# A change to a kernel

A Trainium2 kernel in raw Bass. Each change is traced through the code before it is run; then its result is given, and at the end why.

## The inputs

From the reference program:

~~~python
kernel_name = 'mk_flamingo_gated_d2_seqx_r4_d7c4d1'
~~~

The reference program's inputs, by name, type and shape:

~~~text
x: float32 [4, 1024, 256]
ctx_768: float32 [4, 77, 192]
g_xattn: float32 [2]
g_ffn: float32 [2]
L0_xattn_Wq: float32 [256, 256]
L0_xattn_bq: float32 [256]
L0_xattn_Wk: float32 [192, 256]
L0_xattn_bk: float32 [256]
L0_xattn_Wv: float32 [192, 256]
L0_xattn_bv: float32 [256]
L0_ffn_gate_w: float32 [8, 256]
L0_ffn_w1: float32 [8, 512, 256]
L0_ffn_w2: float32 [8, 256, 512]
L0_ffn_w3: float32 [8, 512, 256]
L1_xattn_Wq: float32 [256, 1024]
L1_xattn_Wk: float32 [192, 1024]
L1_xattn_Wv: float32 [192, 1024]
L1_xattn_Wo: float32 [1024, 256]
L1_xattn_bo: float32 [256]
L1_ffn_gate_w: float32 [8, 256]
L1_ffn_w_gate: float32 [8, 1024, 256]
L1_ffn_w_up: float32 [8, 1024, 256]
L1_ffn_w_down: float32 [8, 256, 1024]
~~~

## The kernel

This version passes the check below. Parts that the changes do not touch are left out, as marked.

~~~python
from contextlib import ExitStack
import concourse.bass as bass
from concourse import mybir
F32 = mybir.dt.float32
F16 = mybir.dt.float16
BF16 = mybir.dt.bfloat16
I32 = mybir.dt.int32
U32 = mybir.dt.uint32
ALU = mybir.AluOpType
ACT = mybir.ActivationFunctionType
AX = mybir.AxisListType
P = 128
B, S, D = 4, 1024, 256
LK, DC = 77, 192
NKEY = B * LK
T = B * S // P
KD = D // P
E = 8
F0 = 512
F1 = 1024
GT = 4
NG = T // GT
# ... lines 23 to 30 left out
BR = 256
NB = BR // P
REG = B * S + BR
NTAB = (E * REG + BR) // P
# ... lines 35 to 40 stand in the diff
class Chain:
    def __init__(self, engine, sem, turn, steps):
        self.engine, self.sem, self.base, self.steps, self.n = engine, sem, turn * steps, steps, 0
    def __call__(self, ins):
        self.n += 1
        ins.then_inc(self.sem, 1)
        self.engine.wait_ge(self.sem, self.base + self.n)
    def end(self):
        assert self.n == self.steps, (self.n, self.steps)
def pipeline(e, n, depth, work, unroll=2, straight=False):
    def step(j, phase):
        for lag, fn in work:
            item = j - lag
            if isinstance(item, int) and not 0 <= item < n:
# ... lines 55 to 69 left out
    def run(g, par):
        if g > 0:
            fn(g, par)
# ... lines 73 to 79 left out
def in_order(e, steps, order, n, straight=False):
    pipeline(e, n, max(lag for _, lag in order) + 1, [(lag, steps[name]) for name, lag in order], straight=straight)
def before(item, mine, other, order, n):
    names = [name for name, _ in order]
    ahead = dict(order)[mine] - dict(order)[other] + (names.index(other) < names.index(mine))
    return least(item + ahead, n)
def program(nc, a, out, tab, n0_rows, x1_rows, n_rows):
    ctx = ExitStack()
    with ctx:
        def sb(name, shape, dt=F32, on=ctx, side=None):
            return on.enter_context(nc.sbuf_tensor(name, shape, dt, side=side))
# ... lines 91 to 94 left out
        X = sb("X", [P, T, D])
        ident = sb("ident", [P, P])
        th = sb("th", [P, 4])
        aff = sb("aff", [P, S // P // 2, 2, B, E])
# ... lines 99 to 109 stand in the diff
        wk = stage[:, 0, 1024:1536].rearrange("p (k n) -> p k n", k=2)
        wv = stage[:, 0, 1536:2048].rearrange("p (k n) -> p k n", k=2)
        wqT = stage[:, 0, 2048:2560].rearrange("p (k n) -> p k n", k=2)
# ... lines 113 to 127 left out
        Vl = sb("Vl", [LK, B, D], F16, a0)
        onesh = sb("onesh", [1, P], F16, a0)
        onesv = sb("onesv", [1, P], F16, a0)
# ... lines 131 to 141 stand in the diff
        shift = [sb(f"shift{n}", [P, 2, GT], F32, a0) for n in range(2)]
        xa = sb("xa", [P, GT, D], F32, a0)
        xc = sb("xc", [P, 2, GT, D], F32, a0)
        xth = sb("xth", [P, 2, KD, GT * P], F16, a0)
        xtl = sb("xtl", [P, 2, KD, GT * P], F16, a0)
        xto = sb("xto", [P, 2, KD, GT * P], F32, a0)
# ... lines 148 to 154 left out
        top = sb("top", [P, T, E], F32, a0)
        ix = sb("ix", [P, GT, E], U32, a0)
        ixf = sb("ixf", [P, GT, E], F32, a0)
        pick = sb("pick", [P, 2, T, E], F32, a0)
        both = sb("both", [P, GT, E], BF16, a0)
# ... lines 160 to 175 stand in the diff
        pa = ExitStack()
        psT = ps("psT", [P, KD, GT * P], F32, pa)
        psS = ps("psS", [P, 512], F32, pa)
# ... lines 179 to 183 left out
        s_x = [sem(f"s_x{g}") for g in range(NG)]
# ... lines 185 to 194 left out
        s_wl = sem("s_wl")
# ... lines 196 to 216 left out
        s_row = sem("s_row")
        s_both = sem("s_both")
        s_rk = sem("s_rk")
        s_slot = sem("s_slot")
        s_sct = [sem(f"s_sct{n}") for n in range(2)]
        s_blk = sem("s_blk")
        s_tab = sem("s_tab")
        s_n0 = [sem(f"s_n0{n}") for n in range(2)]
        s_keep = sem("s_keep")
        s_gap = sem("s_gap")
        s_gape = sem("s_gape")
        s_wt = sem("s_wt")
        HW = W0E // 2
        PE0_ORDER = [("ranks", 5), ("transpose_probs", 2), ("logits", 4), ("scores", 1), ("transposes_out", 3),
                     ("attend", 2), ("transposes_in", 0)]
# ... lines 232 to 245 stand in the diff
        zeros3 = zeros.unsqueeze(1).to_broadcast([P, DUMP // P, D])
        n0v = n0_rows[0:B * S, :].rearrange("(t p) d -> p t d", p=P)
        x1v = x1_rows[0:B * S, :].rearrange("(t p) d -> p t d", p=P)
        def attn0_sync(sp):
# ... lines 250 to 253 left out
            sp.dma_start(X[:, 0:GT, :], xv[:, 0:GT, :]).then_inc(s_x[0], 16)
# ... lines 255 to 257 left out
            for g in range(1, NG):
                sp.dma_start(X[:, GT * g:GT * g + GT, :], xv[:, GT * g:GT * g + GT, :]).then_inc(s_x[g], 16)
            def load_weights(g, par):
                if g == 0:
                    sp.wait_ge(s_setpe, 5 + B)
                wait(sp, s_wl, 2 * (g - 1))
                sp.dma_start(stage[:, par, :], a["w0"][g]).then_inc(s_ws[par], 16)
            def store_rows(g):
                tiles = slice(GT * g, GT * g + GT)
                sp.wait_ge(s_xn[1], GT * g + GT)
                sp.dma_start(n0v[:, tiles, :], xc[:, g % 2, :, :]).then_inc(s_n0[g % 2], 16)
                sp.dma_start(x1v[:, tiles, :], X[:, tiles, :]).then_inc(s_keep, 16)
            load_weights(0, 0)
            sp.wait_ge(s_pc, 10)
            sp.dma_start(tab.rearrange("(p i) c -> p (i c)", p=P), fill.rearrange("p i c -> p (i c)")).then_inc(s_tab, 16)
            for rows in (n0_rows, x1_rows):
                sp.dma_start(rows[B * S:B * S + DUMP, :].rearrange("(n p) d -> p n d", p=P), zeros3).then_inc(s_tab, 16)
            for g in range(1, E):
                load_weights(g, g % 2)
# ... lines 277 to 285 stand in the diff
            ch(pool.affine_select(out=ident[:], in_=ident[:], compare_op=ALU.not_equal, fill=1.0,
                                  base=0, pattern=[[-1, P]], channel_multiplier=1))
# ... lines 288 to 293 stand in the diff
            ch(pool.memset(tri8[:], 1.0))
            ch(pool.affine_select(out=tri8[:], in_=tri8[:], compare_op=ALU.is_ge, fill=0.0,
                                  base=0, pattern=[[1, E], [-1, E]], channel_multiplier=0))
            pool.iota(iota8[:], [[1, E]], base=0, channel_multiplier=0, allow_small_or_imprecise_dtypes=True)
            pool.iota(reg8[:], [[REG, E]], base=0, channel_multiplier=0, allow_small_or_imprecise_dtypes=True)
            ch(pool.iota(base[:], [[REG, E]], base=0, channel_multiplier=0, allow_small_or_imprecise_dtypes=True))
            ch(pool.iota(thr[:], [[0, E], [BR, B * S // BR]], base=0, channel_multiplier=0,
                         allow_small_or_imprecise_dtypes=True))
            ch(pool.iota(iotaj[:], [[1, NB0]], base=0, channel_multiplier=0, allow_small_or_imprecise_dtypes=True))
            ch.end()
            pool.iota(tokw[:, :, :, 0], [[P, T], [0, 2]], base=0, channel_multiplier=1)
            pool.iota(fill[:, :, 0], [[1, NTAB]], base=B * S, channel_multiplier=0)
            pool.memset(fill[:, :, 1], 0)
            pool.memset(zeros, 0.0).then_inc(s_pc, 1)
            def rstd_of(n):
                def run(g, par):
                    pool.wait_ge(s_mv[n], GT * g + GT)
                    wait(pool, s_xn[n], GT * (g - 1))
                    pool.tensor_scalar(rstd[n][:, par, :], mv[n][:, par, :, 1], EPS, None, ALU.add).then_inc(s_rstd[n], 1)
# ... lines 313 to 329 stand in the diff
            act.dma_start(bks[:], a["bk0"]).then_inc(s_w2, 16)
            act.dma_start(bqs[:], a["bq0"]).then_inc(s_w2, 16)
            act.dma_start(gts[:], a["gate0"]).then_inc(s_w2, 16)
            act.dma_start(th[:, 0:2], a["g_xattn"].partition_broadcast(P)).then_inc(s_w2, 16)
            act.dma_start(th[:, 2:4], a["g_ffn"].partition_broadcast(P)).then_inc(s_w2, 16)
            def normalise(n):
                def run(g, par):
# ... lines 337 to 339 left out
                    else:
                        wait(act, s_n0[par], 16 * (g // 2))
                        wait(act, s_tab, 16 * 3 if g == 1 else 0)
# ... lines 343 to 368 left out
            def high_out(g, par):
                wait(act, s_lg, g - 1)
                for k in range(KD):
                    act.wait_ge(s_xt[1], KD * g + k + 1)
                    act.activation(xto[:, par, k, :], psT[:, k, :], ACT.Copy).then_inc(s_xh[1], 1)
            def weights_high(g, par):
                act.wait_ge(s_ws[par], 16 * (g // 2) + 16)
                act.activation(Wh[:, bass.ds(g * W0E, W0E)], stage[:, par, :], ACT.Copy, scale=SW).then_inc(s_wh, 1)
# ... lines 377 to 383 left out
            def gap_exp(g, par):
                act.wait_ge(s_gap, g + 1)
                wait(act, s_wt, 4 * (g - 1))
# ... lines 387 to 395 left out
            steps = dict(high_in=high_in, high_out=high_out, exps=exps, probs_high=probs_high, weights_high=weights_high,
# ... lines 397 to 399 left out
        def attn0_tensor(pe):
# ... lines 401 to 417 left out
            def transposes(n):
                def run(g, par):
                    pe.wait_ge(s_xn[n], GT * g + GT)
                    src = xa[:, :, :] if n == 0 else xc[:, par, :, :]
                    for k in range(KD):
                        mine, other = (("transposes_in", "transposes_out"), ("transposes_out", "transposes_in"))[n]
# ... lines 424 to 476 left out
            def logits(g, par):
                pe.wait_ge(s_xh[1], KD * g + KD)
                wait(pe, s_cho, 4 * g - 2)
                for i in range(GT):
                    t = slice(i * P, (i + 1) * P)
                    for k in range(KD):
                        last = pe.matmul(psL[:, i * E:(i + 1) * E], xto[:, par, k, t], gts[:, k, :],
                                         start=(k == 0), stop=(k == KD - 1))
                last.then_inc(s_lg, 1)
            def ranks(g, par):
                pe.wait_ge(s_both, g + 1)
                wait(pe, s_row, 4 * g - 2)
# ... lines 489 to 494 left out
                last.then_inc(s_rk, 1)
            Vh2 = Vh[:, :, :].rearrange("p b d -> p (b d)")
            Vl2 = Vl[:, :, :].rearrange("p b d -> p (b d)")
# ... lines 498 to 503 stand in the diff
                    if n == 0:
                        dve.wait_ge(s_x[g], 16)
                    else:
                        dve.wait_ge(s_res, GT * g + GT)
                    rows = X[:, bass.ds(GT * g, GT), :]
                    for i in range(GT):
                        dve.bn_stats(st[n][:, i, :], rows[:, i, :]).then_inc(s_st[n], 1)
                    for i in range(GT):
                        dve.wait_ge(s_st[n], GT * g + i + 1)
                        dve.bn_aggr(mv[n][:, par, i, :], st[n][:, i, :]).then_inc(s_mv[n], 1)
                return run
            def shift_of(n):
                def run(g, par):
                    dve.wait_ge(s_rstd[n], 3 * g + 2)
                    dve.scalar_tensor_tensor(shift[n][:, par, :], mv[n][:, par, :, 0], -1.0, rstd[n][:, par, :],
                                             ALU.mult, ALU.mult).then_inc(s_rstd[n], 1)
# ... lines 520 to 529 left out
            dve.scalar_tensor_tensor(bvl[:], bvs[:], SW, bvh[:], ALU.mult, ALU.subtract).then_inc(s_cvl, 1)
            for m in range(KD):
                dve.wait_ge(s_setact, 3 + m)
                dve.scalar_tensor_tensor(Ml[:, m, :], (psS, psP)[m][:, 0:NKEY], SM, Mh[:, m, :],
                                         ALU.mult, ALU.subtract).then_inc(s_setdve, 1)
            dve.wait_ge(s_setact, 5)
            dve.scalar_tensor_tensor(c0l[:], psL[0:1, 0:NKEY], SX * SM, c0h[:], ALU.mult, ALU.subtract).then_inc(s_setdve, 1)
            def low_in(g, par):
                for k in range(KD):
                    dve.wait_ge(s_xh[0], KD * g + k + 1)
                    dve.scalar_tensor_tensor(xtl[:, par, k, :], psT[:, k, :], SX, xth[:, par, k, :],
                                             ALU.mult, ALU.subtract).then_inc(s_xl, 1)
            scores4 = psS[:, 0:GT * LK].rearrange("p (i k) -> p i k", i=GT)
            def largest(g, par):
                dve.wait_ge(s_sc, g + 1)
                dve.tensor_reduce(smax[:], scores4, AX.X, ALU.max).then_inc(s_smax, 1)
# ... lines 546 to 557 left out
            def probs_low(g, par):
                dve.wait_ge(s_pth, g + 1)
                dve.scalar_tensor_tensor(ptl[:], psP[0:LK, :], SP, pth[:], ALU.mult, ALU.subtract).then_inc(s_ptl, 1)
            def residual(g, par):
# ... lines 562 to 564 left out
                for i in range(GT):
                    dve.scalar_tensor_tensor(rows[:, i, :], psO[:, i, :], cf[:, par, i:i + 1], rows[:, i, :],
                                             ALU.mult, ALU.add).then_inc(s_res, 1)
            def weights_low(half):
                def run(g, par):
                    at = bass.ds(g * W0E + half * HW, HW)
                    dve.wait_ge(s_wh, g + 1)
                    dve.scalar_tensor_tensor(Wl[:, at], stage[:, par, half * HW:(half + 1) * HW], SW, Wh[:, at],
                                             ALU.mult, ALU.subtract).then_inc(s_wl, 1)
                return run
            def top_logits(g, par):
# ... lines 576 to 593 left out
            def chosen(g, par):
                dve.wait_ge(s_cho, 4 * g + 4)
                wait(dve, s_rk, g)
                tiles = slice(GT * g, GT * g + GT)
                dve.tensor_tensor(both[:], pick[:, 0, tiles, :], pick[:, 1, tiles, :], ALU.add).then_inc(s_both, 1)
            def add_base(g, par):
                tiles = slice(GT * g, GT * g + GT)
                dve.wait_ge(s_rk, g + 1)
                dve.tensor_tensor(rank[:, tiles, :], psR[:, 0:GT * E].rearrange("p (i e) -> p i e", i=GT),
                                  base[:].unsqueeze(1).to_broadcast([P, GT, E]), ALU.add).then_inc(s_row, 1)
                dve.wait_ge(s_row, 4 * g + 1)
                dve.tensor_tensor(base[:], base[:], psR[:, GT * E:GT * E + E], ALU.add).then_inc(s_row, 1)
            def own_ranks(g, par):
                dve.wait_ge(s_row, 4 * g + 2)
# ... lines 608 to 610 left out
                last.then_inc(s_row, 1)
            def own_rows(g, par):
                dve.wait_ge(s_row, 4 * g + 3)
                wait(dve, s_slot, g)
# ... lines 615 to 622 stand in the diff
                dve.tensor_tensor(gap[:, par, :], top[:, tiles, 1], top[:, tiles, 0], ALU.subtract).then_inc(s_gap, 1)
            def share_sum(g, par):
                dve.wait_ge(s_gape, g + 1)
                dve.tensor_scalar(share[:], gape[:, par, :], 1.0, None, ALU.add).then_inc(s_wt, 1)
            def share_of(g, par):
                dve.wait_ge(s_wt, 4 * g + 1)
                dve.reciprocal(share[:], share[:]).then_inc(s_wt, 1)
            def weight_first(g, par):
                dve.wait_ge(s_wt, 4 * g + 2)
                dve.tensor_scalar(tokf[:, GT * g:GT * g + GT, 0, 1], share[:], th[:, 2:3], 1.0 / (SH * SW),
                                  ALU.mult, ALU.mult).then_inc(s_wt, 1)
            def weight_second(g, par):
                tiles = slice(GT * g, GT * g + GT)
                dve.wait_ge(s_wt, 4 * g + 3)
                dve.tensor_tensor(tokf[:, tiles, 1, 1], gape[:, par, :], tokf[:, tiles, 0, 1], ALU.mult).then_inc(s_wt, 1)
            tokf = tokw[:].rearrange("p t c n -> p (t c n)").bitcast(F32).rearrange("p (t c n) -> p t c n", t=T, c=2)
            def values_low(g, par):
                for b in range(B if g == 0 else 0):
# ... lines 641 to 646 stand in the diff
                         top_floats=top_floats, one_hot=one_hot, chosen=chosen, add_base=add_base, own_ranks=own_ranks,
# ... lines 648 to 674 stand in the diff
        UP, DOWN = KD * F0, 2 * KD * F0
        e0 = ExitStack()
        bx = sb("bx", [P, 2, NB, D], F32, e0)
        bxh = sb("bxh", [P, 2, KD, BR], F16, e0)
        bxl = sb("bxl", [P, 2, KD, BR], F16, e0)
        sil = sb("sil", [P, 2, HF, BR], F32, e0)
        hid = sb("hid", [P, 2, HF, BR], F32, e0)
        hh = sb("hh", [P, 2, FT, BR], F16, e0)
        hl = sb("hl", [P, 2, FT, BR], F16, e0)
        H, DH = 16, 64
        HP = H // 2
# ... lines 686 to 692 stand in the diff
        gts1 = sb("gts1", [P, KD, E], F32, r1, "right")
        thx1 = sb("thx1", [P, 1], F32, r1, "right")
        r2 = ExitStack()
        PIECES = [("ctx1", "ctxT", NKEY, SK), ("wk1", "wk1", H * DH, SW), ("wv1", "wv1", H * DH, SW),
                  ("wq1", "wqT1", D, SW), ("wo1", "wo1", D, SW)]
        tiles_of = {"ctx1": 2, "wk1": 2, "wv1": 2, "wq1": HP, "wo1": HP}
        split1 = {name: [sb(f"{name}{part}", [P, tiles_of[name] * cols], F16, r2, "right") for part in "hl"]
                  for name, _, cols, _ in PIECES}
        r3 = ExitStack()
        raw1 = sb("raw1", [P, HP * D], F32, r3, "right")
        r3.close()
        e0.close()
        def regions(i):
            name, _, cols, _ = PIECES[i]
# ... lines 707 to 724 left out
        b_yo = sem("b_yo")
        b_out = [sem(f"b_out{n}") for n in range(2)]
        BDEPTH = 4
# ... lines 728 to 740 stand in the diff
                sp.dma_start(tabs[:, bass.ds(j, 1), :, :].rearrange("p j n c -> p (j n) c"),
                             tab[bass.ds(row, BR), :].rearrange("(n p) c -> p n c", p=P)).then_inc(b_tab[par], 16)
            def load_piece(j, par):
# ... lines 744 to 746 left out
                name, src, cols, _ = PIECES[i]
                wait(sp, b_w1l, i)
                for rows, c0_, c1_ in regions(i):
                    if tiles_of[name] == HP:
                        sp.dma_start(raw1[:].rearrange("p (k d) -> p k d", d=D), a[src].rearrange("(k p) d -> p k d", p=P))\
                          .then_inc(b_w1, 16)
# ... lines 753 to 768 stand in the diff
                                            bass.IndirectOffsetOnAxis(tabs[:, j, n, 0:1], 0)).then_inc(b_in[par], 16)
# ... lines 770 to 780 stand in the diff
                wait(pe, b_xl, j - 1)
                for k in range(KD):
                    for n in range(NB):
# ... lines 784 to 786 left out
            def up(half):
                def run(j, par):
                    if half == 0:
                        of_block[par] = pe.value_load(blkw[0:1, bass.ds(j, 1)], min_val=0, max_val=(E - 1) * W0E)
# ... lines 791 to 814 left out
        def ffn0_scalar(act):
# ... lines 816 to 820 left out
                def run(j, par):
                    act.wait_ge(b_g[half], j + 1)
                    act.activation(sil[:, half, :, :], psG[half][:, :, :], ACT.Silu, scale=1.0 / (SX * SW))\
                       .then_inc(b_sil[half], 1)
                return run
            def results(j, par):
                act.wait_ge(b_y, j + 1)
                if not isinstance(j, int) or j >= 2:
                    act.wait_ge(b_out[par], 16 * NB * (j // 2))
# ... lines 830 to 833 left out
            def high_piece(j, par):
# ... lines 835 to 838 left out
                act.wait_ge(b_w1, 32 + 16 * sum(len(regions(n)) for n in range(i + 1)))
# ... lines 840 to 843 left out
        def ffn0_vector(dve):
            def rows_low(j, par):
                dve.wait_ge(b_xh, j + 1)
                dve.scalar_tensor_tensor(bxl[:, par, :, :], psX[par][:, :, :], SX, bxh[:, par, :, :],
                                         ALU.mult, ALU.subtract).then_inc(b_xl, 1)
            def hidden(half):
                def run(j, par):
# ... lines 851 to 859 left out
                    dve.tensor_tensor(hl[:, par, f, :], hid[:, half, :, :], hh[:, par, f, :], ALU.subtract)\
                       .then_inc(b_hl[half], 1)
                return run
            def low_piece(j, par):
# ... lines 864 to 866 left out
                name, _, _, scale = PIECES[i]
                dve.wait_ge(b_w1h, i + 1)
                for rows, c0_, c1_ in regions(i):
# ... lines 870 to 876 stand in the diff
        NC = HP + 2
        QK = CK // 4
        SM1 = SM * DH ** -0.5
# ... lines 880 to 902 left out
        u_z = sem("u_z")
# ... lines 904 to 915 left out
        def prep_sync(sp):
            sp.wait_ge(b_out[0], 16 * NB * ((NB0 + 1) // 2))
            sp.wait_ge(b_out[1], 16 * NB * (NB0 // 2))
            for g in range(NG):
                sp.dma_start(X[:, GT * g:GT * g + GT, :], x1v[:, GT * g:GT * g + GT, :]).then_inc(u_x, 16)
            sp.wait_ge(u_b, 2)
            sp.wait_ge(u_nl, 5 * B)
            sp.dma_start(N1[HP * KR:HP * KR + 1, :, HP, :], bo4[:].rearrange("p b a d -> p b (a d)").to_broadcast([1, B, 2 * D])).then_inc(u_n1, 16)
        def prep_gpsimd(pool):
            pool.wait_ge(b_y, NB0)
# ... lines 926 to 930 left out
        def prep_tensor(pe):
# ... lines 932 to 934 left out
            for m in range(HP):
                if m == 2:
                    pe.wait_ge(b_yo, NB0)
# ... lines 938 to 977 left out
        def prep_scalar(act):
            act.activation(bo4[:, :, 0, :], bo[:].unsqueeze(1), ACT.Copy, scale=SV).then_inc(u_b, 1)
# ... lines 980 to 1002 left out
        def prep_vector(dve):
            dve.wait_ge(b_y, NB0)
# ... lines 1005 to 1008 left out
            dve.scalar_tensor_tensor(bo4[:, :, 1, :], bo[:].unsqueeze(1), SV, bo4[:, :, 0, :],
                                     ALU.mult, ALU.subtract).then_inc(u_b, 1)
# ... lines 1011 to 1026 left out
            for b in range(B):
                for m in range(KD):
                    for bank in range(4):
                        dve.wait_ge(u_mh, (KD * 4) * b + (4 * m + bank + 1))
                        dve.scalar_tensor_tensor(M1l[:, b, m, bank * QK:(bank + 1) * QK], psM[bank][:, 0:QK], SM1 / (SK * SW),
                                                 M1h[:, b, m, bank * QK:(bank + 1) * QK],
                                                 ALU.mult, ALU.subtract).then_inc(u_ml, 1)
                    for v in N_TURNS[m]:
                        dve.wait_ge(u_nh, 5 * b + (v + 1))
                        dve.scalar_tensor_tensor(N1[:, b, 2 * v:2 * v + 2, D:2 * D], psN[(5 * b + v) % 4][:, :, :],
                                                 SV / (SK * SW), N1[:, b, 2 * v:2 * v + 2, 0:D],
                                                 ALU.mult, ALU.subtract).then_inc(u_nl, 1)
# ... lines 1039 to 1110 left out
        def attn1_gpsimd(pool):
            def rstd_of(n):
                def run(t, par):
                    pool.wait_ge(c_mv[n], 2 * t + 2)
                    pool.tensor_scalar(rs1[n][:, par, :], mv1[n][:, par, 1:2], EPS, None, ALU.add).then_inc(c_rs[n], 1)
                    pool.wait_ge(c_rs[n], 2 * t + 1)
                    pool.tensor_tensor(rs1[n][:, par, :], rs1[n][:, par, :], mhalf[:, 0:1], ALU.pow).then_inc(c_rs[n], 1)
                return run
# ... lines 1119 to 1136 left out
            steps = dict(rstd_out=rstd_of(1), rstd_in=rstd_of(0),
                         normalise_probs=normalise_probs)
            in_order(pool, steps, POOL_ORDER, T, straight=True)
        def attn1_scalar(act):
# ... lines 1141 to 1150 left out
                def run(t, par):
                    a_, b_ = CH[n]
                    act.wait_ge(c_pt[n], t + 1)
                    wait(act, c_av[n], t)
                    act.activation(pt1[:, a_:b_, 0, :], psP1[n % 2][:, 0:b_ - a_, :], ACT.Copy, scale=SP).then_inc(c_ph, 1)
                return run
            def exps(half):
                def run(t, par):
                    act.wait_ge(c_sub[half], t + 1)
                    wait(act, c_pn, t - 1)
                    for q in (2 * half, 2 * half + 1):
                        for i in range(4):
                            h = 4 * q + i
                            ins = act.activation(pr1[:, par, h * LK:(h + 1) * LK], psS1[:, q, i * LK:(i + 1) * LK], ACT.Exp,
                                                 bias=mx1[:, h:h + 1], scale=1.0 / (SX * SM), accum_out=sum1[:, par, h:h + 1])
                    ins.then_inc(c_exp[half], 1)
                return run
            steps = dict(high_in=high_in, copy_out=copy_out, exps0=exps(0), exps1=exps(1),
# ... lines 1169 to 1173 left out
        def attn1_tensor(pe):
            def transposes(n):
                def run(t, par):
                    read = (c_xl, c_xe)
                    pe.wait_ge(c_xn[n], t + 1)
                    wait(pe, read[n], t)
                    wait(pe, read[1 - n], before(t, *(("transposes_out", "transposes_in") if n else
                                                      ("transposes_in", "transposes_out")), PE_ORDER, T))
                    for k in range(KD):
                        cols = slice(k * P, (k + 1) * P)
                        last = pe.transpose((psXa, psXr)[n][:, k, :], xn1[n][:, par, cols], ident[:])
                    last.then_inc(c_xt[n], 1)
                return run
            def scores(half):
                def run(t, par):
                    pe.wait_ge(c_xl, t + 1)
                    wait(pe, c_exp[half], t)
                    for q in (2 * half, 2 * half + 1):
                        for k in range(KD):
                            at = bass.ds((t // (S // P)) * (KD * CK) + (k * CK + q * QK), QK)
                            last = mm3(pe, psS1[:, q, 0:QK], xh1[:, par, k, :], xl1[:, par, k, :],
                                       M1hf[:, at], M1lf[:, at], k == 0, k == KD - 1)
                    last.then_inc(c_sc[half], 1)
                return run
            def logits(t, par):
                pe.wait_ge(c_xe, t + 1)
                wait(pe, c_res, before(t, "logits", "outputs0", PE_ORDER, T))
# ... lines 1201 to 1204 left out
                def run(t, par):
                    pe.wait_ge(c_pn, t + 1)
                    a_, b_ = CH[n]
                    wait(pe, c_pe[(2, 1, 0)[n]], t + 1 if n == 2 else t)
                    for c in range(a_, b_):
                        ins = pe.transpose(psP1[n % 2][:, c - a_, :], pn1[:, par, c * P:(c + 1) * P], ident[:])
                    ins.then_inc(c_pt[n], 1)
                return run
            def outputs(n):
                def run(t, par):
                    a_, b_ = CH[n]
                    pe.wait_ge(c_pe[n], t + 1)
                    if n == 0:
                        wait(pe, c_res, t)
                    for c in range(a_, b_):
                        at = (t // (S // P)) * (NC * 2 * D) + c * 2 * D
                        ins = mm3(pe, psO1, pt1[:, c, 0, :], pt1[:, c, 1, :], N1f[:, bass.ds(at, D)],
                                  N1f[:, bass.ds(at + D, D)], c == 0, c == NC - 1)
                    ins.then_inc(c_av[n], 1)
# ... lines 1224 to 1227 left out
            steps = dict(transposes_in=transposes(0), transposes_out=transposes(1), scores0=scores(0), scores1=scores(1),
# ... lines 1229 to 1234 left out
        def attn1_vector(dve):
            def stats(n):
                def run(t, par):
                    row = X[:, bass.ds(t, 1), :].rearrange("p t d -> p (t d)")
                    if n == 1:
                        apart(dve, c_res, t + 1)
                    dve.bn_stats(st1[n][:], row).then_inc(c_mv[n], 1)
                return run
            def moments(n):
                def run(t, par):
                    apart(dve, c_mv[n], 2 * t + 1)
                    dve.bn_aggr(mv1[n][:, par, :], st1[n][:]).then_inc(c_mv[n], 1)
                return run
            def normalise(n):
                def run(t, par):
                    row = X[:, bass.ds(t, 1), :].rearrange("p t d -> p (t d)")
                    dve.wait_ge(c_rs[n], 2 * t + 2)
                    wait(dve, c_xt[n], t - 1)
                    if n == 1 and (not isinstance(t, int) or t >= 2):
                        dve.wait_ge(c_out[par], 32 * (t // 2))
                    dve.tensor_scalar(xn1[n][:, par, :], row, mv1[n][:, par, 0:1], rs1[n][:, par, :],
                                      ALU.subtract, ALU.mult).then_inc(c_xn[n], 1)
                return run
            def low_in(t, par):
# ... lines 1259 to 1262 left out
                def run(t, par):
                    a_, b_ = CH[n]
                    dve.wait_ge(c_ph, 3 * t + n + 1)
                    dve.scalar_tensor_tensor(pt1[:, a_:b_, 1, :], psP1[n % 2][:, 0:b_ - a_, :], SP, pt1[:, a_:b_, 0, :],
                                             ALU.mult, ALU.subtract).then_inc(c_pe[n], 1)
                return run
            def largest(half):
                def run(t, par):
                    dve.wait_ge(c_sc[half], t + 1)
                    wait(dve, c_exp[half], t)
                    dve.tensor_reduce(mx1[:, half * HP:(half + 1) * HP].rearrange("p (q h) -> p q h", q=2),
                                      psS1[:, 2 * half:2 * half + 2, 0:QK].rearrange("p q (h k) -> p q h k", k=LK),
                                      AX.X, ALU.max).then_inc(c_mx[half], 1)
                return run
            def maxima(half):
                def run(t, par):
                    m = mx1[:, half * HP:(half + 1) * HP]
                    dve.wait_ge(c_mx[half], t + 1)
                    dve.tensor_scalar(m, m, -1.0 / (SX * SM), None, ALU.mult).then_inc(c_sub[half], 1)
# ... lines 1282 to 1293 left out
            steps = dict(probs_low0=probs_low(0), probs_low1=probs_low(1), probs_low2=probs_low(2),
# ... lines 1295 to 1309 left out
            HT = S // P // 2
            for b in range(B):
                tiles = slice(b * 2 * HT, (b + 1) * 2 * HT)
# ... lines 1313 to 1396 left out
        def topk_gpsimd(pool):
# ... lines 1398 to 1400 left out
            for j in range(2):
                cols = slice(j * (W1E // 2), (j + 1) * (W1E // 2))
# ... lines 1403 to 1414 left out
        def topk_vector(dve):
# ... lines 1416 to 1418 left out
            for r in range(ROUNDS):
                cols = slice(8 * r, 8 * r + 8)
# ... lines 1421 to 1450 left out
        def ffn1_gpsimd(pool):
# ... lines 1452 to 1454 left out
            def gather(j, ph):
# ... lines 1456 to 1462 left out
            def add(j, ph):
# ... lines 1464 to 1513 left out
                def run(j, ph):
                    half, wp = ph % 2, ph // 2
                    if isinstance(j, int) and j < 2:
                        return
                    if f == 0:
                        act.wait_ge(d_w[half], 16 * (j // 2) + 16)
                        wait(act, d_y, 2 * (j - 3))
                    at = half * (W1E // 2) + f * WC
                    act.activation(W1h[:, wp, at:at + WC], w1s[:, half, f * WC:(f + 1) * WC], ACT.Copy, scale=SW)\
                       .then_inc(d_wh, 1)
# ... lines 1524 to 1531 left out
                def run(j, ph):
                    act.wait_ge(d_g, FT1 * j + (f + 1))
                    wait(act, d_hid, 2 * FT1 * j + (2 * f - 3))
                    act.activation(sil1[:, f % 2, :], psG1[f % 2][:], ACT.Silu, scale=1.0 / (SX * SW)).then_inc(d_sil, 1)
# ... lines 1536 to 1548 left out
        def ffn1_vector(dve):
            def weights_low(f):
                def run(j, ph):
                    half, wp = ph % 2, ph // 2
                    if isinstance(j, int) and j < 2:
                        return
                    at = half * (W1E // 2) + f * WC
                    dve.wait_ge(d_wh, FT1 * (j - 2) + (f + 1))
                    dve.scalar_tensor_tensor(W1l[:, wp, at:at + WC], w1s[:, half, f * WC:(f + 1) * WC], SW,
                                             W1h[:, wp, at:at + WC], ALU.mult, ALU.subtract).then_inc(d_wl, 1)
                return run
            def rows_low(j, ph):
# ... lines 1561 to 1565 left out
            def hidden(f):
# ... lines 1567 to 1622 left out
def kernel(**inputs):
# ... lines 1624 to 1626 left out
    def tiles(w, n):
# ... lines 1628 to 1651 left out
        "gate1": tiles(i["L1_ffn_gate_w"].T, KD),
# ... lines 1653 to 1659 left out
    tab = nc.dram_tensor("tab", (E * REG + BR, 2), I32, kind="Internal").ap()
# ... lines 1661 to 1666 left out
~~~

## The check

Each version is built for the chip and then run in the instruction-level simulator with its race detector on. The run must end, and the outputs must be finite and agree with the reference within bounds. A version can fail by a data race, a semaphore race, a deadlock, NaN or inf, wrong values, a read of memory that it has not written, or a refusal by the build. The simulator fills memory that was never written with NaN and refuses most reads of bytes that still belong to an earlier tile.

## Change 1, to the kernel above

~~~diff
--- before.py
+++ after.py
@@ -35,6 +35,8 @@
 DUMP = 3 * P
 NB0 = (2 * B * S + E * (BR - 1)) // BR
 W0E = 2 * KD * F0 + (F0 // P) * D
+GE = 5
+NBE = (2 * GE * GT * P - E * (BR - 1)) // BR
 def wait(e, sem, value):
     if not isinstance(value, int) or value > 0:
         e.wait_ge(sem, value)
@@ -99,11 +101,31 @@
         gval = sb("gval", [P, 2 * S // E // P, B * E])
         gidx = sb("gidx", [P, 2 * S // E // P, B * E], I32)
         mhalf = sb("mhalf", [P, GT])
+        tabs = sb("tabs", [P, NB0, NB, 2], I32)
         l0 = ExitStack()
         Wh = sb("Wh", [P, E * W0E], F16, l0)
         Wl = sb("Wl", [P, E * W0E], F16, l0)
         blkrow = sb("blkrow", [P, NB0], I32, l0)
         blkw = sb("blkw", [P, NB0], I32, l0)
+        thr = sb("thr", [P, E, B * S // BR], F32, l0)
+        tri8 = sb("tri8", [P, E, E], F32, l0)
+        iotaj = sb("iotaj", [P, NB0], F32, l0)
+        base = sb("base", [P, E], F32, l0)
+        reg8 = sb("reg8", [P, E], F32, l0)
+        cnt = sb("cnt", [P, E], F32, l0)
+        more = sb("more", [P, E, B * S // BR], F32, l0)
+        nblk = sb("nblk", [P, E], F32, l0)
+        tri8n = sb("tri8n", [P, E, E], F32, l0)
+        cum = sb("cum", [P, E], F32, l0)
+        ej = sb("ej", [P, NB0], F32, l0)
+        mj = sb("mj", [P, NB0], F32, l0)
+        lt = sb("lt", [P, NB0], F32, l0)
+        tokw = sb("tokw", [P, T, 2, 2], I32, l0)
+        slots = sb("slots", [P, NG, 2, GT], I32, l0)
+        most = sb("most", [P, E + 1], F32, l0)
+        taken = sb("taken", [P, E + 1], F32, l0)
+        rest = sb("rest", [P, E], F32, l0)
+        start = sb("start", [P, E], F32, l0)
         a0 = ExitStack()
         stage = sb("stage", [P, 2, W0E], F32, a0)
         ctxT = stage[:, 0, 0:2 * NKEY].rearrange("p (k n) -> p k n", k=2)
@@ -131,11 +153,6 @@
         trib = sb("trib", [P, P], BF16, a0)
         onesb = sb("onesb", [P, P], BF16, a0)
         iota8 = sb("iota8", [P, E], F32, a0)
-        reg8 = sb("reg8", [P, E], F32, a0)
-        thr = sb("thr", [P, E, B * S // BR], F32, a0)
-        tri8 = sb("tri8", [P, E, E], F32, a0)
-        iotaj = sb("iotaj", [P, NB0], F32, a0)
-        base = sb("base", [P, E], F32, a0)
         st = [sb(f"st{n}", [P, GT, 6], F32, a0) for n in range(2)]
         mv = [sb(f"mv{n}", [P, 2, GT, 2], F32, a0) for n in range(2)]
         rstd = [sb(f"rstd{n}", [P, 2, GT], F32, a0) for n in range(2)]
@@ -160,16 +177,6 @@
         rank = sb("rank", [P, T, E], F32, a0)
         prod = sb("prod", [P, 2, GT, E], F32, a0)
         slotf = sb("slotf", [P, 2, GT], F32, a0)
-        slots = sb("slots", [P, 2, 2, GT], I32, a0)
-        cnt = sb("cnt", [P, E], F32, a0)
-        more = sb("more", [P, E, B * S // BR], F32, a0)
-        nblk = sb("nblk", [P, E], F32, a0)
-        tri8n = sb("tri8n", [P, E, E], F32, a0)
-        cum = sb("cum", [P, E], F32, a0)
-        ej = sb("ej", [P, NB0], F32, a0)
-        mj = sb("mj", [P, NB0], F32, a0)
-        lt = sb("lt", [P, NB0], F32, a0)
-        tokw = sb("tokw", [P, T, 2, 2], I32, a0)
         gap = sb("gap", [P, 2, GT], F32, a0)
         gape = sb("gape", [P, 2, GT], F32, a0)
         share = sb("share", [P, GT], F32, a0)
@@ -232,14 +239,15 @@
         ACT0_ORDER = [("normalise_out", 3), ("gap_exp", 4), ("normalise_in", 0), ("high_out", 3), ("exps", 1),
                       ("values_high", 1), ("weights_high", 2), ("high_in", 0), ("probs_high", 1)]
         DVE0_ORDER = [("stats_in", 0), ("chosen", 5), ("residual", 3), ("reciprocals", 2), ("stats_out", 3),
-                      ("add_base", 5), ("low_in", 1), ("values_low", 2), ("own_ranks", 5), ("weight_second", 5),
-                      ("own_rows", 5), ("place", 5), ("shift_out", 3), ("weights_low1", 4), ("top_logits", 4),
+                      ("add_base", 5), ("early_counts", 5), ("low_in", 1), ("values_low", 2), ("own_ranks", 5), ("weight_second", 5),
+                      ("own_rows", 5), ("place", 5), ("early_list", 6), ("shift_out", 3), ("weights_low1", 4), ("top_logits", 4),
                       ("shift_in", 0), ("gap", 4), ("probs_low", 2), ("share_sum", 4), ("top_experts", 4),
                       ("factors", 2), ("largest", 1), ("share", 4), ("maxima", 1), ("top_floats", 4),
                       ("weight_first", 4), ("weights_low0", 3), ("one_hot", 4)]
-        POOL0_ORDER = [("rstd_out", 3), ("rstd_in", 0), ("scatter", 5)]
-        done = xa[:].rearrange("p i d -> p (i d)")[:, 0:NB0 * E].rearrange("p (j e) -> p j e", e=E)
-        done2 = xto[:, 0, :, :].rearrange("p k n -> p (k n)")[:, 0:NB0 * E].rearrange("p (j e) -> p j e", e=E)
+        POOL0_ORDER = [("rstd_out", 3), ("scatter_last", 6), ("rstd_in", 0), ("scatter", 5)]
+        afff = aff[:].rearrange("p t h b e -> p (t h b e)")
+        def done_of(n):
+            return afff[:, 0:n * E].rearrange("p (j e) -> p j e", e=E)
         spare = xc[:, 1, :, :].rearrange("p i d -> p (i d)")
         fill = spare[:, 0:2 * NTAB].bitcast(I32).rearrange("p (i c) -> p i c", c=2)
         zeros = spare[:, 2 * NTAB:2 * NTAB + D]
@@ -277,9 +285,20 @@
                 store_rows(g - 1)
             store_rows(E - 1)
             for n in range(2):
-                sp.wait_ge(s_n0[n], 16 * (NG // 2))
-            sp.wait_ge(s_keep, 16 * NG)
+                sp.wait_ge(s_n0[n], 16 * ((GE + 1 - n) // 2))
+            sp.wait_ge(s_blk, EARLY_STEPS)
+            sp.wait_ge(s_sct[0], 16 * 2 * GT * GE)
         W2_ALL = 9 * 16
+        EARLY_STEPS = 14
+        LATE_STEPS = 19
+        def scatter_tile(pool, g, k):
+            for c in range(2):
+                pool.indirect_dma_start(tab[:, :], bass.IndirectOffsetOnAxis(slots[:, g, c, k:k + 1], 0),
+                                        tokw[:, GT * g + k, c, :], None, bounds_check=E * REG - 1,
+                                        oob_is_err=True).then_inc(s_sct[g // GE], 16)
+        def scatter_ready(pool, g):
+            pool.wait_ge(s_slot, g + 1)
+            pool.wait_ge(s_wt, 4 * g + 4)
         def attn0_gpsimd(pool):
             ch = Chain(pool, s_pc, 0, 9)
             ch(pool.memset(ident[:], 0.0))
@@ -288,6 +307,8 @@
             pool.memset(onesv[:], SC)
             pool.memset(onesh[:], 1.0)
             pool.memset(mhalf[:], -0.5)
+            pool.memset(most[:, 0:1], 0.0)
+            pool.memset(taken[:, E:E + 1], 0.0)
             ch(pool.memset(onesb[:], 1.0))
             ch(pool.affine_select(out=trib[:], in_=onesb[:], compare_op=ALU.is_gt, fill=0.0,
                                   base=0, pattern=[[1, P]], channel_multiplier=-1))
@@ -313,17 +334,17 @@
                     pool.wait_ge(s_rstd[n], 3 * g + 1)
                     pool.tensor_tensor(rstd[n][:, par, :], rstd[n][:, par, :], mhalf[:], ALU.pow).then_inc(s_rstd[n], 1)
                 return run
-            def scatter(g, par):
-                pool.wait_ge(s_slot, g + 1)
-                pool.wait_ge(s_wt, 4 * g + 4)
-                if g == 0:
-                    pool.wait_ge(s_tab, 16 * 3)
-                for k in range(GT):
-                    for c in range(2):
-                        pool.indirect_dma_start(tab[:, :], bass.IndirectOffsetOnAxis(slots[:, par, c, k:k + 1], 0),
-                                                tokw[:, GT * g + k, c, :], None, bounds_check=E * REG - 1,
-                                                oob_is_err=True).then_inc(s_sct[par], 16)
-            steps = dict(rstd_out=rstd_of(1), rstd_in=rstd_of(0), scatter=scatter)
+            def scatter(tiles):
+                def run(g, par):
+                    if g >= GE:
+                        return
+                    scatter_ready(pool, g)
+                    if g == 0:
+                        pool.wait_ge(s_tab, 16 * 3)
+                    for k in tiles:
+                        scatter_tile(pool, g, k)
+                return run
+            steps = dict(rstd_out=rstd_of(1), rstd_in=rstd_of(0), scatter=scatter(range(3)), scatter_last=scatter(range(3, GT)))
             in_order(pool, steps, POOL0_ORDER, NG, straight=True)
         def attn0_scalar(act):
             act.dma_start(wqT, a["wqT0"].rearrange("(k p) d -> p k d", p=P)).then_inc(s_w2, 16)
@@ -498,6 +519,27 @@
             steps = dict(transposes_in=transposes(0), transposes_out=transposes(1), scores=scores,
                          transpose_probs=transpose_probs, attend=attend, logits=logits, ranks=ranks)
             in_order(pe, steps, PE0_ORDER, NG, straight=True)
+        def block_counts(dve, ch):
+            ch(dve.tensor_tensor(more[:], cnt[:].unsqueeze(2).to_broadcast([P, E, B * S // BR]), thr[:], ALU.is_gt))
+            ch(dve.tensor_reduce(nblk[:], more[:], AX.X, ALU.add))
+            if ch.base:
+                ch(dve.tensor_tensor(rest[:], nblk[:], taken[:, 0:E], ALU.subtract))
+                ch(dve.tensor_tensor(start[:], nblk[:], taken[:, 1:E + 1], ALU.subtract))
+            mine = rest if ch.base else nblk
+            ch(dve.tensor_tensor(tri8n[:], tri8[:], mine[:].unsqueeze(1).to_broadcast([P, E, E]), ALU.mult))
+            ch(dve.tensor_reduce(cum[:], tri8n[:], AX.X, ALU.add))
+        def experts_of(dve, ch, done, blocks, cols):
+            n = cols.stop - cols.start
+            jj = iotaj[:, 0:n].unsqueeze(2).to_broadcast([P, n, E])
+            ch(dve.tensor_tensor(done, cum[:].unsqueeze(1).to_broadcast([P, n, E]), jj, ALU.is_le))
+            ch(dve.tensor_reduce(ej[:, cols], done, AX.X, ALU.add))
+            ch(dve.tensor_tensor(done, done, blocks[:].unsqueeze(1).to_broadcast([P, n, E]), ALU.mult))
+            ch(dve.tensor_reduce(mj[:, cols], done, AX.X, ALU.add))
+        def place_blocks(dve, ch, cols):
+            ch(dve.scalar_tensor_tensor(lt[:, cols], ej[:, cols], float(REG), mj[:, cols], ALU.mult, ALU.add))
+            ch(dve.tensor_scalar(ej[:, cols], ej[:, cols], float(E - 1), float(W0E), ALU.min, ALU.mult))
+            dve.tensor_copy(blkrow[:, cols], lt[:, cols])
+            ch(dve.tensor_copy(blkw[:, cols], ej[:, cols]))
         def attn0_vector(dve):
             def stats(n):
                 def run(g, par):
@@ -615,8 +657,7 @@
                 dve.tensor_reduce(slotf[:], prod[:], AX.X, ALU.add).then_inc(s_row, 1)
             def place(g, par):
                 dve.wait_ge(s_row, 4 * g + 4)
-                wait(dve, s_sct[par], 16 * 2 * GT * (g // 2))
-                dve.tensor_copy(slots[:, par, :, :], slotf[:]).then_inc(s_slot, 1)
+                dve.tensor_copy(slots[:, g, :, :], slotf[:]).then_inc(s_slot, 1)
             def gap_of(g, par):
                 dve.wait_ge(s_cho, 4 * g + 1)
                 tiles = slice(GT * g, GT * g + GT)
@@ -641,6 +682,23 @@
                     dve.wait_ge(s_setact, 6 + b // 2 * 2 + 2)
                     dve.scalar_tensor_tensor(Vl[:, b, :], psO[0:LK, b, :], SV / (SC * SW), Vh[:, b, :], ALU.mult, ALU.subtract)\
                        .then_inc(s_setdve, 1)
+            early = Chain(dve, s_blk, 0, EARLY_STEPS)
+            def early_counts(g, par):
+                if g != GE - 1:
+                    return
+                dve.wait_ge(s_row, 4 * g + 2)
+                early(dve.scalar_tensor_tensor(cnt[:], base[:], float(1 - BR), reg8[:], ALU.add, ALU.subtract))
+            def early_list(g, par):
+                if g != GE - 1:
+                    return
+                block_counts(dve, early)
+                done = done_of(NBE)
+                cols = slice(0, NBE)
+                experts_of(dve, early, done, nblk, cols)
+                early(dve.tensor_tensor(mj[:, cols], iotaj[:, cols], mj[:, cols], ALU.subtract))
+                early(dve.tensor_scalar(mj[:, cols], mj[:, cols], float(BR), None, ALU.mult))
+                place_blocks(dve, early, cols)
+                early.end()
             steps = dict(values_low=values_low, stats_in=after_first(stats(0)), stats_out=stats(1), shift_in=after_first(shift_of(0)), shift_out=shift_of(1),
                          low_in=low_in, largest=largest, maxima=maxima,
                          reciprocals=reciprocals, factors=factors, top_logits=top_logits, top_experts=top_experts,
@@ -648,27 +706,9 @@
                          own_rows=own_rows, place=place,
                          probs_low=probs_low, residual=residual, gap=gap_of,
                          weights_low0=weights_low(0), weights_low1=weights_low(1),
-                         share_sum=share_sum, share=share_of, weight_first=weight_first, weight_second=weight_second)
+                         share_sum=share_sum, share=share_of, weight_first=weight_first, weight_second=weight_second,
+                         early_counts=early_counts, early_list=early_list)
             in_order(dve, steps, DVE0_ORDER, NG, straight=True)
-            ch = Chain(dve, s_blk, 0, 15)
-            ch(dve.tensor_tensor(cnt[:], base[:], reg8[:], ALU.subtract))
-            ch(dve.tensor_tensor(more[:], cnt[:].unsqueeze(2).to_broadcast([P, E, B * S // BR]), thr[:], ALU.is_gt))
-            ch(dve.tensor_reduce(nblk[:], more[:], AX.X, ALU.add))
-            ch(dve.tensor_tensor(tri8n[:], tri8[:], nblk[:].unsqueeze(1).to_broadcast([P, E, E]), ALU.mult))
-            ch(dve.tensor_reduce(cum[:], tri8n[:], AX.X, ALU.add))
-            jj = iotaj[:].unsqueeze(2).to_broadcast([P, NB0, E])
-            ch(dve.tensor_tensor(done, cum[:].unsqueeze(1).to_broadcast([P, NB0, E]), jj, ALU.is_le))
-            ch(dve.tensor_reduce(ej[:], done, AX.X, ALU.add))
-            ch(dve.tensor_tensor(done2, done, nblk[:].unsqueeze(1).to_broadcast([P, NB0, E]), ALU.mult))
-            ch(dve.tensor_reduce(mj[:], done2, AX.X, ALU.add))
-            ch(dve.tensor_tensor(mj[:], iotaj[:], mj[:], ALU.subtract))
-            ch(dve.tensor_scalar(lt[:], ej[:], float(E), float(BR), ALU.is_lt, ALU.mult))
-            ch(dve.tensor_tensor(mj[:], mj[:], lt[:], ALU.mult))
-            ch(dve.scalar_tensor_tensor(lt[:], ej[:], float(REG), mj[:], ALU.mult, ALU.add))
-            ch(dve.tensor_scalar(ej[:], ej[:], float(E - 1), float(W0E), ALU.min, ALU.mult))
-            dve.tensor_copy(blkrow[:], lt[:])
-            ch(dve.tensor_copy(blkw[:], ej[:]))
-            ch.end()
         a0.close()
         FT = F0 // P
         HF = FT // 2
@@ -686,7 +726,6 @@
         SK = 64.0
         r1 = ExitStack()
         yo = sb("yo", [P, 2, NB, D], F32, r1, "right")
-        tabs = sb("tabs", [P, NB0, NB, 2], I32, r1, "right")
         tabsf = tabs[:].rearrange("p j n c -> p (j n c)").bitcast(F32)
         bo = sb("bo", [1, D], F32, r1, "right")
         bo4 = sb("bo4", [1, 1, 2, D], F16, r1, "right")
@@ -728,13 +767,20 @@
         b_w1 = sem("b_w1")
         b_w1h = sem("b_w1h")
         b_w1l = sem("b_w1l")
-        FIRST_PIECE = 4
+        FIRST_PIECE = 10
         PEEL = FIRST_PIECE + len(PIECES)
         def piece_of(j):
             i = j - FIRST_PIECE if isinstance(j, int) else -1
             return i if 0 <= i < len(PIECES) else None
         def ffn0_sync(sp):
             def load_table(j, par):
+                if isinstance(j, int) and j == NBE:
+                    sp.wait_ge(s_blk, EARLY_STEPS + LATE_STEPS)
+                    sp.wait_ge(s_sct[1], 16 * 2 * GT * (NG - GE))
+                    for n in range(2):
+                        sp.wait_ge(s_n0[n], 16 * (NG // 2))
+                    sp.dma_start(gts1[:], a["gate1"]).then_inc(b_w1, 16)
+                    sp.dma_start(bo[:], a["bo1"]).then_inc(b_w1, 16)
                 if not isinstance(j, int) or j >= 2:
                     sp.wait_ge(b_tab[par], 16 * (j // 2))
                 row = sp.value_load(blkrow[0:1, bass.ds(j, 1)], min_val=0, max_val=E * REG)
@@ -753,16 +799,14 @@
                     else:
                         sp.dma_start(raw1[0:rows, c0_:c1_], a[src][(c0_ // cols) * P:(c0_ // cols) * P + rows, :])\
                           .then_inc(b_w1, 16)
-            sp.wait_ge(s_blk, 15)
-            for n in range(2):
-                sp.wait_ge(s_sct[n], 16 * T)
-            sp.dma_start(gts1[:], a["gate1"]).then_inc(b_w1, 16)
-            sp.dma_start(bo[:], a["bo1"]).then_inc(b_w1, 16)
             pipeline(sp, NB0, PEEL + 1, [(0, load_table), (2, load_piece)])
+        LATE_SCATTERS = {1: (2,), 2: (3, 4), 3: (5,), 4: (6,), 5: (7,), 6: (8,), 7: (9,), 8: (10,), 9: (11,)}
         def ffn0_gpsimd(pool):
             def gather(j, ph):
                 par = j % 2
                 pool.wait_ge(b_tab[par], 16 * (j // 2) + 16)
+                if j == 0:
+                    pool.wait_ge(s_wl, 2 * (E - 1))
                 wait(pool, b_xt, j - 1)
                 for n in range(NB):
                     pool.indirect_dma_start(bx[:, par, n, :], None, n0_rows[:, :],
@@ -770,11 +814,21 @@
             def add(j, ph):
                 par = j % 2
                 pool.wait_ge(b_yo, j + 1)
+                if j == 0:
+                    pool.wait_ge(s_keep, 16 * NG)
                 wait(pool, b_out[1 - par], 16 * NB * ((j + 1) // 2))
                 for n in range(NB):
                     pool.indirect_dma_start(x1_rows[:, :], bass.IndirectOffsetOnAxis(tabs[:, j, n, 0:1], 0),
                                             yo[:, par, n, :], None, compute_op=ALU.add).then_inc(b_out[par], 16)
-            pipeline(pool, NB0, BDEPTH, [(0, gather), (3, add)], straight=True)
+            def late_scatter(j, ph):
+                for n in LATE_SCATTERS.get(j, ()):
+                    g, k = GE + n // GT, n % GT
+                    scatter_ready(pool, g)
+                    scatter_tile(pool, g, k)
+            scatter_ready(pool, GE)
+            for k in range(2):
+                scatter_tile(pool, GE, k)
+            pipeline(pool, NB0, BDEPTH, [(0, gather), (0, late_scatter), (3, add)], straight=True)
         def ffn0_tensor(pe):
             def transposes(j, par):
                 pe.wait_ge(b_in[par], 16 * NB * (j // 2) + 16 * NB)
@@ -870,7 +924,27 @@
                     ins = dve.scalar_tensor_tensor(split1[name][1][0:rows, c0_:c1_], raw1[0:rows, c0_:c1_], scale,
                                                    split1[name][0][0:rows, c0_:c1_], ALU.mult, ALU.subtract)
                 ins.then_inc(b_w1l, 1)
-            pipeline(dve, NB0, PEEL, [(2, hidden(0)), (1, rows_low), (2, hidden(1)), (1, low_piece)])
+            late = Chain(dve, s_blk, EARLY_STEPS, 1)
+            late.steps = LATE_STEPS
+            cols = slice(NBE, NB0)
+            done = done_of(NB0 - NBE)
+            def late_list(j, par):
+                if not isinstance(j, int):
+                    return
+                if j == 0:
+                    dve.wait_ge(s_row, 4 * NG - 2)
+                    late(dve.tensor_scalar(most[:, 1:E + 1], cum[:], float(NBE), None, ALU.min))
+                    late(dve.tensor_tensor(taken[:, 0:E], most[:, 1:E + 1], most[:, 0:E], ALU.subtract))
+                    late(dve.tensor_tensor(cnt[:], base[:], reg8[:], ALU.subtract))
+                    block_counts(dve, late)
+                if j == 1:
+                    experts_of(dve, late, done, start, cols)
+                    late(dve.scalar_tensor_tensor(mj[:, cols], iotaj[:, 0:NB0 - NBE], taken[:, 0:1], mj[:, cols], ALU.add, ALU.subtract))
+                    late(dve.tensor_scalar(lt[:, cols], ej[:, cols], float(E), float(BR), ALU.is_lt, ALU.mult))
+                    late(dve.tensor_tensor(mj[:, cols], mj[:, cols], lt[:, cols], ALU.mult))
+                    place_blocks(dve, late, cols)
+                    late.end()
+            pipeline(dve, NB0, PEEL, [(2, hidden(0)), (1, rows_low), (2, hidden(1)), (1, low_piece), (2, late_list)])
         l0.close()
         CK = H * LK
         KM, KR = P // 2, LK - P // 2
~~~

### Trace

1. The diff, hunk by hunk.
- Constants: GE=5, and NBE=(2·5·4·128−8·255)//256=3080//256=12. NB0=10232//256=39, NG=8, T=32.
- `tabs` moves to the permanent left side. `thr`, `tri8`, `base`, `cnt`, `tokw`, `slots` (now [P,8,2,4]) and others move from a0 to l0. `most`, `taken`, `rest`, `start` are new.
- Orders: `early_counts` 5, `early_list` 6, `scatter_last` 6. `done` scratch moves onto `aff`.
- attn0_sync: the closing waits shrink to early ones, with s_blk 14 and s_sct[0] 640.
- attn0_gpsimd: two memsets; scatter split into 3+1 tiles, only for g<5, on s_sct[g//5].
- New helpers `block_counts`, `experts_of`, `place_blocks`. `place` loses its s_sct wait. The old 15-step list is removed.
- ffn0: FIRST_PIECE 4→10; waits and the gts1/bo loads move to j==12; gather(0) waits s_wl 14; add(0) waits s_keep 128; late scatters and `late_list` are added.

2. Are the first 12 blocks well defined? `early_counts` gives cnt=base−255−reg8. `more` tests c−255>256k, so nblk=floor(c/256). Five groups give 5120 entries over 8 experts, so the sum is at least (5120−2040)/256, hence at least 12. ej<E for every j<12, and all rows of these blocks come from groups 0..4. `base` is read at s_row≥18, before add_base(5) on the same DVE. cnt is captured, so `early_list` at step 10 is unaffected by add_base(5).

3. Late formulas. tri8 makes cum inclusive. taken[e]=min(cum[e],12)−min(cum[e−1],12), read before `block_counts` overwrites cum. start[e]=nblk[e]−taken[e+1]. With q=ej, mj=Σ_{<q}nblk−Σ_{1..q}taken. Then i+taken[0]−mj=i−Σ_{<q}rest+taken[q], the wanted index in expert q. For q=8 the `is_lt` factor zeroes it and the row is E·REG, inside the table. taken[:,8] is written by the Pool memset. Finite and correct.

4. Chain counts. Early: 1+4+4+2+3=14. Late: 3+6+4+3+3=19. Base is 14·1=14, steps is then set to 19, and the end is s_blk=33. Both `end()` asserts hold, and `if ch.base` is false early, true late.

5. Scratch size. aff holds 4·2·4·8=256 floats; 12·8=96 and 27·8=216 fit. Its visible role is layer 1; other users stand in omitted lines.

6. Do the smaller sync waits suffice for n0? s_n0[0]≥48 could in principle be met by mixed completions of stores 4 and 6. Store 6 needs s_xn[1]≥28, and normalise_out(6) has `wait(act, s_n0[par], 16 * (g // 2))`=48, so store 4 has landed before 6 is issued. For par 1, ≥32 is likewise reached before store 5 is issued. Blocks 0..11 gather only rows of groups 0..4. At j==12 both are waited to 64.

7. Table rows. s_sct[0] receives 5·4·2·16=640, exactly the wait; s_sct[1] receives 3·8·16=384=16·2·4·3. Late scatters write ranks above those of groups 0..4, so they do not touch full early blocks. Could concurrent scatters and table loads be flagged on whole-tensor ranges? The earlier version already left a group's eight scatters into `tab[:, :]` mutually unordered, which suggests actual addresses are compared. LATE_SCATTERS lists n=2..11 plus 0,1, all 12 tiles, by step 9. Table 12 needs them, gather(9) does not: no cycle.

8. `place` without its wait: slots is indexed by g, so no slot is reused. tokw is per tile, in l0, and l0 closes after the ffn0 functions.

9. What do e0 buffers overwrite now that attn0 may still run? Both stage and e0 start after l0. stage is 2·3072·4=24576 B. e0: bx 4096, bxh 2048, bxl 2048, sil 4096, hid 4096, hh 4096, hl 4096, total 24576. The first four fill exactly par 0 (12288 B). Is s_wl≥14 enough, since the last value is 16? DVE order is L0(0), L1(0), L0(1)..., so 14 is L1(6), the last par-0 reader. Weights 7 live in par 1, under hid/hh/hl. Those follow DVE work issued after weights_low(7), which itself waits s_wh 8. The gather is safe.

10. Wh/Wl for all experts before the first `up`: the low rows come from rows_low(0) on DVE, after all attn0_vector work. The consuming wait on b_xl in `up` is in omitted lines.

11. Right side space. Right: yo 4096, bo 1024, bo4 1024, gts1 64, thx1 32, split1 2·1248+8·4096=35264, raw1 8192; total 49696. Left: X 32768, ident 512, th 32, aff 1024, gval 256, gidx 256, mhalf 32, tabs 640 = 35520. l0: 98304+3616=101920. With e0 24576 the left is 162016. Sum 211712, against about 208 KiB=212992 given by the Trainium skill's SBUF page. It fits by about 1,100 B if the omitted lines 91-94 allocate nothing.

12. Do right-side writes hit live a0 bytes? gts1, bo and piece loads come at sync step 12; load_table(12) runs first in the step and waits s_blk 33, s_sct[1] and all n0 stores. load_piece(10) follows in that step. b_w1 still gets its 32 first. yo is written after b_y, which follows hidden(0) on DVE, so only n0 stores from xc could remain; xc lies well below the top, since many later a0 tensors sit above it.

13. Peeling. Sync depth goes 10→16 and the last piece step 10→16; DVE depth 9→15, steps 9→15. Offset and parity match the earlier case, and late_list sees integers 0 and 1. The peel lines are omitted.

14. PSUM. PE leaves attn0 after ranks(7), which needs s_both 8, so only psR can still be read, by add_base(7). The first PE writes are psX; `up` follows DVE's rows_low. Whether psX shares psR's bank depends on omitted allocations; psT is first in pa, so psX being first would land there, where high_out(7) precedes logits(7).

15. x1 adds: add(0) waits s_keep 128 for all eight stores, and Pool waited s_tab 48 at scatter 0. The removed sync wait is covered.

16. Weighing. No fault follows from printed lines. The riskiest access is gather(0) into bx over stage, closed by `pool.wait_ge(s_wl, 2 * (E - 1))`; next are the unseen PSUM layout and detector treatment of tab and n0_rows. A pass is expected.

Verdict before the run: it passes the check (chance of passing: 75 in 100).

### Result

The version passed the check. It also gave the right result on a Trainium2 chip.

## Why change 1 passed

A near version failed with a data race:

~~~text
RaceCondition: Single-core race (core 0)
WRITE(V1h) without proper synchronization with prior op READ(tabs) that updates b_out0 to 624, but this WRITE only waited on b_out0 >= 608.
Prior Instruction I-1527 :  PL DMACopy out=[dt.float32@x1_rows_set:[[256, 4480], [1, 256]]] in=[dt.float32@yo_set:[[1024, 128], [1, 256]], dt.int32@tabs_set+152:[[156, 128], [1, 1]], R[Pool_last_index_1525]] queue=qPoolDynamic mode=Copy oob_is_err=True cce_op=AluOpType.add single_packet=False ant_dge_precooked=False  update:S[b_out0]+=16
Current Instruction I-1535 :  PL Memset out=[dt.float32@V1h_set+32:[[2048, 64], [64, 32], [1, 32]]] mode=Const constant=0  update:S[u_z]++1
~~~

From that version to this one:

~~~diff
--- before.py
+++ after.py
@@ -102,4 +102,5 @@
         gidx = sb("gidx", [P, 2 * S // E // P, B * E], I32)
         mhalf = sb("mhalf", [P, GT])
+        tabs = sb("tabs", [P, NB0, NB, 2], I32)
         l0 = ExitStack()
         Wh = sb("Wh", [P, E * W0E], F16, l0)
@@ -122,5 +123,4 @@
         tokw = sb("tokw", [P, T, 2, 2], I32, l0)
         slots = sb("slots", [P, NG, 2, GT], I32, l0)
-        tabs = sb("tabs", [P, NB0, NB, 2], I32, l0)
         most = sb("most", [P, E + 1], F32, l0)
         taken = sb("taken", [P, E + 1], F32, l0)
~~~

The easiest place to break was the lifetime of `tabs`. The last `add` scatter-adds read their row offsets from `tabs[:, j, n, 0:1]` and may still be in flight when Pool reaches the layer-1 set-up.

`NB0` is 39, so the last block, 38, uses parity 0. Its two DMAs raise `b_out[0]` from 608 to 624 and then 640. The last wait in `add` on that semaphore is in `add(37)`: `wait(pool, b_out[1 - par], 16 * NB * ((j + 1) // 2))`, which is 608. The `b_out` waits in `prep_sync` hold only the sync queue.

In the near version `tabs` stood in `l0`. After `l0.close()` those bytes went to `V1h`, and the message names Pool's memset of `V1h`, which had waited only for 608, against the DMA that reads `tabs` and brings `b_out0` to 624.

This version allocates `tabs = sb("tabs", [P, NB0, NB, 2], I32)` before `l0`, in the outer context, so `l0.close()` does not free it. In the original kernel `tabs` was in `r1` on the right, also outside `l0`.

The deciding rule comes from the message and the code: bytes read by an unfinished DMA may be reallocated to an engine's write only if that write is ordered after the DMA's completion, for example by a wait for its full completion count.

The trace in hindsight. The forecast was right. The recount gives 12 early blocks, chains of 14 and 19 steps, and 211712 of about 212,800 bytes. But the place where the near version broke was not tested: step 1 notes "`tabs` moves to the permanent left side", and step 11 only adds its 640 bytes. Step 8 closes the lifetimes of `slots` and `tokw` in `l0`, not that of `tabs` past `l0.close()`. Step 16 names `gather(0)` over `stage` as the riskiest access; its wait on `s_wl` does close that overlap.

Steps 5, 10, 11, 13 and 14 rest partly on left-out lines, and step 7 guesses that the detector compares actual addresses. The pass settles, for the simulator, the doubts about space, PSUM layout and unordered `tab` accesses.

To carry over. When a change moves a buffer into another allocation scope, find the last DMA that reads it, offset tables included, and check that whatever reuses the bytes after the scope closes waits for that DMA's full semaphore count.
